# A change to a kernel

A Trainium2 kernel in raw Bass. Each change is traced through the code before it is run; then its result is given, and at the end why.

## The inputs

From the reference program:

~~~python
kernel_name = 'mk_macaron_d2_jaxref_r8_3252b5'
~~~

The reference program's inputs, by name, type and shape:

~~~text
L0_attn_x: float32 [16, 256, 128]
L0_attn_w_qkv: float32 [384, 128]
L0_attn_w_gated: float32 [128, 128]
L0_attn_w_proj: float32 [128, 128]
L0_attn_gn_weight: float32 [128]
L0_attn_gn_bias: float32 [128]
L0_ffn_rW1: float32 [128, 512]
L0_ffn_rb1: float32 [512]
L0_ffn_rW2: float32 [512, 512]
L0_ffn_rb2: float32 [512]
L0_ffn_rW3: float32 [512, 8]
L0_ffn_rb3: float32 [8]
L0_ffn_eW1: float32 [8, 128, 512]
L0_ffn_eb1: float32 [8, 512]
L0_ffn_eW2: float32 [8, 512, 128]
L0_ffn_eb2: float32 [8, 128]
L1_attn_w_qkv: float32 [384, 128]
L1_attn_w_proj: float32 [128, 128]
L1_attn_b_proj: float32 [128]
L1_ffn_wq: float32 [128, 128]
L1_ffn_wk: float32 [128, 128]
L1_ffn_wv: float32 [128, 128]
L1_ffn_wp: float32 [128, 128]
L1_ffn_wo: float32 [128, 128]
L1_ffn_ln1_g: float32 [128]
L1_ffn_ln1_b: float32 [128]
L1_ffn_ln2_g: float32 [128]
L1_ffn_ln2_b: float32 [128]
L1_ffn_sel_w: float32 [128, 32]
L1_ffn_keys: float32 [32, 128, 128]
L1_ffn_values: float32 [32, 128, 128]
~~~

## The kernel

This version passes the check below. Parts that the changes do not touch are left out, as marked.

~~~python
from contextlib import ExitStack
import numpy as np
import concourse.bass as bass
from concourse import mybir
F32 = mybir.dt.float32
F32R = mybir.dt.float32r
BF16 = mybir.dt.bfloat16
U32 = mybir.dt.uint32
ALU = mybir.AluOpType
ACT = mybir.ActivationFunctionType
AX = mybir.AxisListType
P = 128
B, T, C = 16, 256, 128
TT = T // P
H, HD = 16, 8
QUAD = 4
# ... lines 17 to 21 left out
ROWS = 96
# ... lines 23 to 27 left out
        self.psum, self.filled, self.emptied, self.per, self.banks = psum, filled, emptied, per, banks
    def nth(self, item, k):
        return item[0] * self.per + k + 1
    def bank(self, item, k):
        return self.psum[:, (item[1] * self.per + k) % self.banks, :]
# ... lines 33 to 42 left out
    def sb(self, name, shape, dt=F32):
        return self.ctx.enter_context(self.nc.sbuf_tensor(f"{self.tag}_{name}", shape, dt))
# ... lines 45 to 61 left out
def is_first(s, at=0):
    return isinstance(s, int) and s == at
def within(s, first, last):
    return not isinstance(s, int) or first <= s <= last
def before(item, n=1):
# ... lines 67 to 69 left out
def routed_ffn(nc, tag, x_sb, k, w):
    G, GT, NB = B // 2, 4, 2
    S = E0 * CAP
    SW, NW = 2 * CAP, E0 // 2
    W = GT * P
    x_g = x_sb[:, :, :].rearrange("p (g t) c -> p g t c", t=GT)
    with ExitStack() as ctx:
# ... lines 77 to 82 left out
        xt = a.sb("xt", [P, W])
# ... lines 84 to 277 left out
        def _(act):
# ... lines 279 to 288 left out
            def take_x(it):
                act.wait_ge(ra.filled, ra.nth(it, 0))
                nc.scalar.activation(xt_hi[:, :], ra.bank(it, 0), ACT.Copy)
                nc.scalar.activation(xt[:, :], ra.bank(it, 0), ACT.Copy).then_inc(ra.emptied, 1)
# ... lines 293 to 298 left out
            def step(it, inner=False):
# ... lines 300 to 306 left out
                if e:
                    act.wait_ge(ea.filled, ea.nth(e, 0))
                    nc.scalar.activation(xd[:, :, 0, :], ea.bank(e, 0)[:, 0:S].rearrange("p (e s) -> p e s", e=E0),
                                         ACT.Copy).then_inc(ea.emptied, 1)
# ... lines 311 to 330 left out
                if e:
                    act.wait_ge(ea.filled, ea.nth(e, 6))
                    nc.scalar.activation(eos[0:SW, 0, :, :].rearrange("p v c -> p (v c)"), ea.bank(e, 6)[0:SW, :],
                                         ACT.Copy).then_inc(ea.emptied, 1)
                    for t in (0, 2):
                        act.wait_ge(ea.filled, ea.nth(e, 7 + t // 2))
                        nc.scalar.activation(gts[0:SW, t, :, :].rearrange("p v c -> p (v c)"),
                                             ea.bank(e, 7 + t // 2)[0:SW, :], ACT.Copy).then_inc(ea.emptied, 1)
# ... lines 339 to 347 left out
            if w.load is not None:
                for hi, full in ((w.rw1_hi[:, :], w.rw1[:, :]), (w.rw2_hi[:, :, :], w.rw2[:, :, :])):
                    nc.scalar.activation(hi, full, ACT.Copy).then_inc(w.router_hi_ready, 1)
            steps(act, 0, G, step, lead=1, trail=2)
        @block.vector
        def _(dve):
# ... lines 354 to 364 left out
            def ln_apply(it):
                i = it[0]
                dve.wait_ge(ln_rstd, i + 1)
                for t in range(GT):
                    nc.vector.tensor_scalar(xn[:, it[1], t, :], x_g[:, i, t, :], mv[:, t, 0:1], rstd[:, t:t + 1],
                                            ALU.subtract, ALU.mult).then_inc(xn_ready, 1)
# ... lines 371 to 389 left out
            def softmax_divide(it):
# ... lines 391 to 398 left out
                nc.vector.tensor_tensor(sc[:, :, :], ex[:, :, :], den[:, :].unsqueeze(2).to_broadcast([P, GT, E0]),
                                        ALU.mult).then_inc(sc_ready, 1)
# ... lines 401 to 458 left out
            def residual(it):
                dve.wait_ge(ev.filled, ev.nth(it, 9))
                xs = x_g[:, it[0], :, :].rearrange("p t c -> p (t c)")
                nc.vector.scalar_tensor_tensor(xs, ev.bank(it, 9), 0.5, xs, ALU.mult, ALU.add)\
                    .then_inc(ev.emptied, 1)
            def step(it, inner=False):
# ... lines 465 to 467 left out
                if is_first(it[0]):
                    ln_measure(it)
                    ln_apply(it)
                    nc.vector.memset(eos[64:ROWS, :, :, :].rearrange("p b v c -> p (b v c)"), 0.0).then_inc(padded, 1)
                    nc.vector.memset(gts[64:ROWS, :, :, :].rearrange("p t v c -> p (t v c)"), 0.0).then_inc(padded, 1)
                    dve.wait_ge(w.router_loaded, w.router_count)
                    if w.load is not None:
                        for n, (lo, full, hi) in enumerate(((w.rw1_lo[:, :], w.rw1[:, :], w.rw1_hi[:, :]),
# ... lines 476 to 518 left out
                if is_first(it[0]):
# ... lines 520 to 525 left out
        def _(pool):
# ... lines 527 to 531 left out
            def weigh(it):
                pool.wait_ge(d_ready, it[0] + 1)
                nc.gpsimd.tensor_tensor(g[:, it[1], :, :], d[:, it[1], :, :],
                                        sc[:, :, :].rearrange("p t e -> p (t e)").unsqueeze(2)
                                        .to_broadcast([P, GT * E0, CAP]), ALU.mult).then_inc(g_ready, 1)
            def rest_of_x(it):
                pool.wait_ge(ra.emptied, ra.done(it, 0))
                nc.gpsimd.tensor_tensor(xt_lo[:, :], xt[:, :], xt_hi[:, :], ALU.subtract).then_inc(xt_ready, 1)
# ... lines 540 to 544 left out
            def step(it, inner=False):
                s = it[0]
                if is_first(s):
# ... lines 548 to 563 left out
        self.psum, self.filled, self.emptied, self.banks = psum, filled, emptied, banks
# ... lines 565 to 576 left out
    def bank(self, it, name):
        return self.psum[:, self._place(it, name)[1] % self.banks, :]
    def done(self, it, name):
        return self.nth(it, name) + self.banks
class Pipeline:
# ... lines 582 to 589 left out
    def attend(it):
        return before(it, 2) if within(it[0], 2, B + 1) else None
    @staticmethod
    def finish(it):
        return before(it, 3) if within(it[0], 3, B + 2) else None
    @staticmethod
    def run(eng, step):
        steps(eng, 0, Pipeline.LAST, step, lead=3, trail=3)
def heads_of(v):
    def at(vm, par, t):
        whole = vm[:, par, t, :, :]
        return bass.AP(whole.tensor, whole.offset, [list(whole.ap[0]), [C + HD, QUAD], [QUAD * HD, H // QUAD], [1, HD]])
    return at(*v)
STACKED = 16 * 2 * len(RUNS)
def slots_of(part, run, each, n):
    return bass.AP(part.tensor, part.offset, [[each, run], [H * n, HD], [1, H * n]])
def stack_parts(sp, parts, scratch, qs, ks, parts_ready, bounced, stacked, passed, sr):
    def step(it, inner=False):
        i, par = it
        if not is_first(i):
# ... lines 610 to 614 left out
        if not is_first(i) and not is_first(i, 1):
            sp.wait_ge(sr.filled, (i - 1) * H)
            sp.sem_inc(passed, 1)
        sp.wait_ge(bounced, i * 16 + 16)
        for first, run in RUNS:
            for dst, which, part, each in ((qs, 0, QSLOT[first], 0), (ks, 1, 0, 2 * P * T)):
                slots = slots_of(scratch[par, 2 * part + which], run, each, T)
                sp.dma_start(dst[first * HD:(first + run) * HD, par, :, :].rearrange("s h t -> s (h t)"), slots)\
                    .then_inc(stacked, 16)
    steps(sp, 0, B - 1, step, lead=2, trail=2)
# ... lines 625 to 632 stand in the diff
        rope, decay, group = a.sb("rope", [P, 4, T]), a.sb("decay", [P, H, T + P]), a.sb("group", [P, P])
        gnw, gnb = a.sb("gnw", [P, 1]), a.sb("gnb", [P, 1])
        stats, mv = a.sb("stats", [P, TT, 6]), a.sb("mv", [P, TT, 2])
        veps, rstd = a.sb("veps", [P, TT]), a.sb("rstd", [P, TT])
        xn = a.sb("xn", [P, TT, C])
        xt = a.sb("xt", [P, T])
        qp, kp = a.sb("qp", [P, 2, T]), a.sb("kp", [P, 2, T])
        qk, rest = a.sb("qk", [P, 2, T]), a.sb("rest", [P, 2, T])
        parts = a.sb("parts", [P, 2, 3, 2, T], BF16)
        qs, ks = k.qs, k.ks
        scratch = nc.dram_tensor(f"{tag}_scratch", (2, 6, P, T), BF16, kind="Internal").ap()
        vm = a.sb("vm", [P, 2, TT, QUAD, C])
# ... lines 645 to 651 stand in the diff
        yn = a.sb("yn", [P, T])
        gated = a.sb("gated", [P, T])
# ... lines 654 to 660 stand in the diff
         y_veps, y_rstd, ga_ready, nb_ready, yn_ready, gated_ready, x_done, passed, decay_loaded) = [a.sem(n) for n in (
             "loaded", "vm_zero", "ln_stats", "ln_aggr", "ln_veps", "ln_rstd", "xn_ready", "qp_turned", "kp_turned",
             "qk_ready", "part1", "rest1", "part2", "parts_ready", "bounced", "stacked", "eg1", "eg2", "one_ready", "silu_ready",
             "av_done", "y_stats", "y_aggr", "dm_ready", "qv_ready", "y_veps", "y_rstd", "ga_ready", "nb_ready",
# ... lines 665 to 669 left out
        def _(sp):
            for dst, src in ((w0[:, :, :], io["w0"].rearrange("p (n c) -> p n c", c=C)), (rope[:, :, :], io["rope"]),
# ... lines 672 to 674 left out
            sp.dma_start(decay[:, :, :], io["decay"]).then_inc(decay_loaded, 16)
            stack_parts(sp, parts, scratch, qs, ks, parts_ready, bounced, stacked, passed, sr)
        @block.tensor
        def _(pe):
            def fill(it, name):
                pe.wait_ge(desk.emptied, desk.nth(it, name))
                return desk.bank(it, name)
            def attend_scores(it, n):
                h = (n % QUAD) * QUAD + n // QUAD
                pe.wait_ge(sr.emptied, sr.nth(it, n))
                out = sr.bank(it, n)
                nc.tensor.matmul(out[:, 0:T], ks[:, it[1], h, 0:P], qs[:, it[1], h, :], start=True, stop=True)
                nc.tensor.matmul(out[:, T:T + P], ks[:, it[1], h, P:T], qs[:, it[1], h, P:T], start=True,
                                 stop=True).then_inc(sr.filled, 1)
            def attend_values(it, n):
# ... lines 690 to 742 stand in the diff
                    pe.wait_ge(stacked, b[0] * STACKED + STACKED)
                    if not is_first(b[0]) and not is_first(b[0], 1):
                        pe.wait_ge(yn_ready, b[0] - 1)
                for n in range(H):
# ... lines 747 to 757 stand in the diff
        def _(act):
            act.sem_inc(desk.emptied, 2)
            def taken(it, name):
                act.wait_ge(desk.filled, desk.nth(it, name))
# ... lines 762 to 770 stand in the diff
                        act.wait_ge(vm_zero, 1)
                    for t in range(TT):
                        last = nc.scalar.activation(
# ... lines 774 to 779 stand in the diff
                if prep:
                    bank = taken(it, "g")
                    if not is_first(prep[0]):
                        act.wait_ge(silu_ready, prep[0])
                    nc.scalar.activation(gate[:, :], bank[:, 0:T], ACT.Copy)
                    nc.scalar.activation(eg[:, :], bank[:, 0:T], ACT.Exp, scale=-1.0).then_inc(desk.emptied, 1)
                if end:
                    bank = taken(it, "o")
                    if not is_first(end[0]):
                        act.wait_ge(x_done, end[0])
                    nc.scalar.activation(ob[:, :, :].rearrange("p t c -> p (t c)"), bank[:, 0:T], ACT.Copy)\
                        .then_inc(desk.emptied, 1)
                if new:
                    bank = taken(it, "xt")
                    nc.scalar.activation(xt[:, :], bank[:, 0:T], ACT.Copy).then_inc(desk.emptied, 1)
                    for name, dst in (("q", qp), ("k", kp)):
                        bank = taken(it, name)
                        if not is_first(new[0]):
                            act.wait_ge(qk_ready, new[0] * 2)
                        nc.scalar.activation(dst[:, :, :].rearrange("p u t -> p (u t)"), bank, ACT.Copy)\
                            .then_inc(desk.emptied, 1)
            Pipeline.run(act, step)
        @block.vector
        def _(dve):
            dve.sem_inc(sr.emptied, AB)
            nc.vector.memset(one[:, :], 1.0).then_inc(one_ready, 1)
            def turn(it, new, name):
                src, turned, u = (qp, qp_turned, 0) if name == "q" else (kp, kp_turned, 2)
                dve.wait_ge(desk.emptied, desk.done(it, name))
                nc.vector.tensor_tensor(src[:, :, :], src[:, :, :], rope[:, u:u + 2, :], ALU.mult).then_inc(turned, 1)
            def small(it, n):
# ... lines 811 to 828 stand in the diff
                        nc.vector.scalar_tensor_tensor(nb[:, :], mean[:, :], ga[:, 0:1], gnb[:, :], ALU.mult,
                                                       ALU.subtract).then_inc(nb_ready, 1)
                        dve.wait_ge(nb_ready, b + 1)
                        nc.vector.tensor_scalar(yn[:, :], y_ps[:, par, 0:T], ga[:, 0:1], nb[:, 0:1], ALU.mult,
# ... lines 833 to 835 left out
                        nc.vector.tensor_tensor(gated[:, :], yn[:, :], silu[:, par, :], ALU.mult)\
                            .then_inc(gated_ready, 1)
                if prep:
                    b, par = prep
                    if n == 1:
                        if not is_first(b) and not is_first(b, 1):
                            dve.wait_ge(bounced, b * 16 - 16)
                        dve.wait_ge(qk_ready, b * 2 + 2)
                        nc.vector.tensor_copy(parts[:, par, 0, :, :], qk[:, :, :]).then_inc(part1, 1)
# ... lines 845 to 856 stand in the diff
                        nc.vector.memset(k.idle, 0.0)
# ... lines 858 to 864 stand in the diff
                                                    ALU.subtract, ALU.mult).then_inc(xn_ready, 1)
                        if is_first(b):
                            nc.vector.memset(vm[:, :, :, :, :].rearrange("p a b c d -> p (a b c d)"), 0.0)\
                                .then_inc(vm_zero, 1)
                            dve.wait_ge(loaded, LOADS)
                    if n == 14:
                        turn(it, new, "q")
                    if n == 15:
                        turn(it, new, "k")
# ... lines 874 to 889 stand in the diff
                    small(it, n)
            dve.wait_ge(k.loaded, k.loaded_count)
            Pipeline.run(dve, step)
        @block.gpsimd
        def _(pool):
            def step(it, inner=False):
                new, prep, end = Pipeline.start(it), Pipeline.prepare(it), Pipeline.finish(it)
                if prep:
                    b, par = prep
                    pool.wait_ge(part1, b + 1)
                    nc.gpsimd.tensor_tensor(rest[:, :, :], qk[:, :, :], parts[:, par, 0, :, :], ALU.subtract)\
# ... lines 901 to 904 left out
                if end:
                    b = end[0]
                    pool.wait_ge(desk.emptied, desk.done(it, "gv"))
# ... lines 908 to 911 left out
                if new:
                    b = new[0]
# ... lines 914 to 917 left out
                if prep:
                    b, par = prep
# ... lines 920 to 922 left out
                if end:
                    b = end[0]
                    pool.wait_ge(desk.emptied, desk.done(it, "o"))
                    nc.gpsimd.tensor_tensor(x_b[:, b, :, :], x_b[:, b, :, :], ob[:, :, :], ALU.add).then_inc(x_done, 1)
                if prep:
                    b, par = prep
                    pool.wait_ge(eg2, b + 1)
                    if not is_first(b) and not is_first(b, 1):
                        pool.wait_ge(gated_ready, b - 1)
                    nc.gpsimd.tensor_tensor(silu[:, par, :], gate[:, :], eg[:, :], ALU.mult).then_inc(silu_ready, 1)
                if new:
                    b = new[0]
                    for u, (src, turned) in enumerate(((qp, qp_turned), (kp, kp_turned))):
                        pool.wait_ge(turned, b + 1)
                        nc.gpsimd.tensor_tensor(qk[:, u, :], src[:, 0, :], src[:, 1, :], ALU.add).then_inc(qk_ready, 1)
            pool.wait_ge(k.loaded, k.loaded_count)
            pool.wait_ge(one_ready, 1)
            Pipeline.run(pool, step)
def head_at(hs):
    return (hs % QUAD) * QUAD + hs // QUAD
def positions_weights(nc, a, io, w):
    w.selw, w.ln = a.sb("selw", [P, E1]), a.sb("ln", [P, 4])
    w.ws = a.sb("ws", [ROWS, 2, H, C], BF16)
# ... lines 946 to 949 left out
    def load(sp):
# ... lines 951 to 957 left out
        for first, run in RUNS:
            for u in range(2):
                sp.dma_start(w.ws[first * HD:(first + run) * HD, u, :, :].rearrange("s h f -> s (h f)"),
# ... lines 961 to 992 left out
def softmax_attention(nc, tag, x_sb, k, io, w=None, x2t_all=None, gates=None):
    rel = w is not None
    x_b = x_sb[:, :, :].rearrange("p (b t) c -> p b t c", t=TT)
    SB = 2 if rel else 4
    NR, RRS, AHEAD, RAW = 16, 8, 5, 4
    TURN = 2 if rel else 3
    VALUES = TURN + 5
    with ExitStack() as ctx:
# ... lines 1001 to 1004 left out
        xn, xt = a.sb("xn", [P, TT, C]), a.sb("xt", [P, T])
        qk, rest = a.sb("qk", [P, 2, T]), a.sb("rest", [P, 2, T])
        parts = a.sb("parts", [P, 2, 3, 2, T], BF16)
        qs, ks = k.qs, k.ks
        scratch = nc.dram_tensor(f"{tag}_scratch", (2, 6, P, T), BF16, kind="Internal").ap()
        vm = a.sb("vm", [P, 2, TT, QUAD, C])
        nm = a.sb("nm", [P, SB, 2])
        zs = a.sb("zs", [P, 2, TT, H])
        pr = a.sb("pr", [P, 4, 2, T])
        pts = a.sb("pts", [P, 2, TT, QUAD, T])
        rz, rz8, rzb = a.sb("rz", [P, TT, H]), a.sb("rz8", [P, TT, H, HD]), a.sb("rzb", [P, T])
        yn, ob = a.sb("yn", [P, T]), a.sb("ob", [P, TT, C])
        if rel:
# ... lines 1018 to 1027 left out
            x2s = xt
# ... lines 1029 to 1033 left out
        sr = Ring(a.ps("sr", [P, SB, 512]), a.sem("sr_filled"), a.sem("sr_emptied"), NR, SB)
        tr = [Ring(a.ps(f"tr{e}", [P, 1, 512]), a.sem(f"tr{e}_filled"), a.sem(f"tr{e}_emptied"), NR // 2, 1)
              for e in range(2)]
        y_ps = a.ps("y", [P, 512])
        desk = Desk(a.ps("desk", [P, 1, 512]), a.sem("desk_filled"), a.sem("desk_emptied"),
                    [("rz", 3), ("v", 1), ("o", 3)] + ([("x2t", 3), ("sel", 3)] if rel else []) +
                    [("xt", 0), ("qk", 0)], 1)
        if rel:
            ur = Ring(a.ps("ur", [P, 2, 512]), a.sem("ur_filled"), a.sem("ur_emptied"), H, 2)
        names = ("loaded wq_scaled vm_zero ln_stats ln_aggr ln_veps ln_rstd xn_ready part1 rest1 part2 parts_ready "
                 "bounced stacked passed nm_ready av_done rz_ready rz8_ready yn_ready bias_added x_done").split()
        (loaded, wq_scaled, vm_zero, ln_stats, ln_aggr, ln_veps, ln_rstd, xn_ready, part1, rest1, part2, parts_ready,
         bounced, stacked, passed, nm_ready, av_done, rz_ready, rz8_ready, yn_ready, bias_added, x_done) = [
# ... lines 1047 to 1053 left out
        attend, finish, prep, new = Pipeline.attend, Pipeline.finish, Pipeline.prepare, Pipeline.start
        def turning(it, n):
            if n >= TURN:
                return (attend(it), n - TURN)
            return (finish(it), NR - TURN + n)
        def relating(it, n, ahead=AHEAD):
            if n + ahead < NR:
# ... lines 1061 to 1067 stand in the diff
        @block.sync
        def _(sp):
            sp.dma_start(wq[:, :, :], io["w4" if rel else "w5"].rearrange("p (n c) -> p n c", c=C)).then_inc(loaded, 16)
            sp.dma_start(wo[:, :], io["w4p" if rel else "w5p"]).then_inc(loaded, 16)
            if rel:
# ... lines 1073 to 1079 left out
            stack_parts(sp, parts, scratch, qs, ks, parts_ready, bounced, stacked, passed, sr)
        @block.tensor
        def _(pe):
            def fill(it, name):
                pe.wait_ge(desk.emptied, desk.nth(it, name))
                return desk.bank(it, name)
            def relate(b, hs):
# ... lines 1087 to 1091 left out
                for u in range(2):
                    mm = nc.tensor.matmul(out[:, u * T:(u + 1) * T], w.ws[:, u, h, :], qs[:, b[1], h, :],
                                          start=True, stop=True)
                mm.then_inc(ur.filled, 1)
            def scores(b, n):
                r, jj, t = n // QUAD, n // 2 % 2, n % 2
                pe.wait_ge(sr.emptied, sr.nth(b, n))
                if rel and t == 0:
                    pe.wait_ge(rr_lo_ready, b[0] * H + n + 2)
                for x in range(2):
                    h = (2 * jj + x) * QUAD + r
                    out = sr.bank(b, n)[:, x * T:(x + 1) * T]
                    mm = nc.tensor.matmul(out, qs[:, b[1], h, t * P:(t + 1) * P], ks[:, b[1], h, :],
                                          start=True, stop=not rel)
                    if rel:
                        at = (slice(None), (n - t + x) % RRS, slice(t * P, (t + 1) * P))
# ... lines 1108 to 1110 left out
                mm.then_inc(sr.filled, 1)
            def turn_round(b, n):
                ring = tr[n % 2]
                pe.wait_ge(ring.emptied, ring.nth(b, n // 2))
                pe.wait_ge(sr.emptied, sr.done(b, n))
# ... lines 1116 to 1121 left out
            def values(b, r):
# ... lines 1123 to 1126 left out
                for st in range(TT):
                    for j in range(QUAD):
                        q = slice(j * QUAD * HD, (j + 1) * QUAD * HD)
                        mm = nc.tensor.matmul(y_ps[q, 0:T], vm[:, b[1], st, r, q], pts[:, r % 2, st, j, :],
                                              start=(r == 0 and st == 0), stop=(r == QUAD - 1 and st == TT - 1),
                                              skip_group_check=True)
                mm.then_inc(av_done, 1)
            def small(it, n):
                b, e = new(it), finish(it)
                if n == 3 and e:
                    pe.wait_ge(rz8_ready, e[0] + 1)
                    out = fill(it, "rz")
# ... lines 1139 to 1142 left out
                if n == VALUES - 3 and prep(it):
                    out = fill(it, "v")
                    for t in range(TT):
                        mm = nc.tensor.matmul(out[:, t * P:(t + 1) * P], xt[:, t * P:(t + 1) * P], wq[:, 2, :],
                                              start=True, stop=True)
                    mm.then_inc(desk.filled, 1)
                if n == VALUES - 1 and e:
                    out = fill(it, "o")
# ... lines 1151 to 1155 left out
                if rel and n == 10 and e:
                    out = fill(it, "x2t")
# ... lines 1158 to 1161 left out
                if rel and n == 12 and e:
                    out = fill(it, "sel")
# ... lines 1164 to 1167 left out
                if n == 13 and b:
                    pe.wait_ge(xn_ready, b[0] * TT + TT)
                    out = fill(it, "xt")
# ... lines 1171 to 1173 left out
                if n == 15 and b:
                    if is_first(b[0]):
                        pe.wait_ge(loaded, LOADS)
                        pe.wait_ge(wq_scaled, 1)
                    out = fill(it, "qk")
                    for u in range(2):
                        mm = nc.tensor.matmul(out[:, u * T:(u + 1) * T], wq[:, u, :], xt[:, :], start=True, stop=True)
                    mm.then_inc(desk.filled, 1)
            def step(it, inner=False):
                if attend(it) and is_first(attend(it)[0]):
# ... lines 1184 to 1186 left out
                for n in range(NR):
# ... lines 1188 to 1192 left out
                    if attend(it):
                        if n == 0 and not rel:
                            pe.wait_ge(stacked, attend(it)[0] * STACKED + STACKED)
                        scores(attend(it), n)
# ... lines 1197 to 1199 left out
                    for r in range(QUAD):
                        at = VALUES + r * QUAD
                        if n == at and attend(it):
                            values(attend(it), r)
                        if n == at - NR and finish(it):
                            values(finish(it), r)
            pe.wait_ge(k.loaded, k.loaded_count)
            Pipeline.run(pe, step)
        def take_turned(eng, b, n, copy):
# ... lines 1209 to 1211 left out
            if n % QUAD < 2 and (r >= 2 or later_than(b, 1)):
                eng.wait_ge(av_done, b[0] * QUAD + r - 1)
# ... lines 1214 to 1216 left out
        def _(act):
            act.sem_inc(desk.emptied, 1)
            act.sem_inc(tr[1].emptied, 1)
            act.sem_inc(sr.emptied, SB)
            def copy(dst, src_):
                return nc.scalar.activation(dst, src_, ACT.Copy)
            def taken(it, name):
                act.wait_ge(desk.filled, desk.nth(it, name))
                return desk.bank(it, name)
            def exponentials(b, n):
# ... lines 1227 to 1232 left out
                for x in range(2):
                    h = head_at(hs + x)
                    last = nc.scalar.activation(pr[:, n % 4, x, :], sr.bank(b, n)[:, x * T:(x + 1) * T], ACT.Exp,
                                                bias=nm[:, n % SB, x:x + 1], accum_out=zs[:, b[1], t, h:h + 1])
                last.then_inc(sr.emptied, 1)
            def small(it, n):
# ... lines 1239 to 1242 left out
                if n == VALUES - 3 and p:
# ... lines 1244 to 1246 left out
                    if not is_first(p[0]) and not is_first(p[0], 1):
                        act.wait_ge(av_done, (p[0] - 1) * QUAD)
# ... lines 1249 to 1277 left out
                if n == 15 and b:
# ... lines 1279 to 1281 left out
                    copy(qk[:, :, :].rearrange("p u t -> p (u t)"), bank).then_inc(desk.emptied, 1)
            def round_terms(b, hs):
                act.wait_ge(rr_ready, b[0] * H + hs + 1)
                if hs % 2 == 0 and (hs >= RRS or later_than(b, 1)):
                    act.wait_ge(sr.filled, b[0] * NR + hs + 2 - RRS)
                nc.scalar.activation(rr_hi[:, hs % RRS, :], rr[:, hs % RAW, :], ACT.Copy).then_inc(rr_hi_ready, 1)
# ... lines 1288 to 1303 left out
        def _(dve):
# ... lines 1305 to 1315 left out
            def normalise(dst, value, mv_, rstd_, ready):
                for t in range(TT):
                    nc.vector.tensor_scalar(dst(t), value(t), mv_[:, t, 0:1], rstd_[:, t:t + 1], ALU.subtract,
                                            ALU.mult).then_inc(ready, 1)
            def once():
# ... lines 1321 to 1323 left out
                nc.vector.memset(vm[:, :, :, :, :].rearrange("p a b c d -> p (a b c d)"), 0.0).then_inc(vm_zero, 1)
# ... lines 1325 to 1328 left out
            def maxima(b, n):
                dve.wait_ge(sr.filled, sr.nth(b, n))
                nc.vector.tensor_reduce(nm[:, n % SB, :], sr.bank(b, n).rearrange("p (x s) -> p x s", x=2), AX.X,
                                        ALU.max, negate=True).then_inc(nm_ready, 1)
            def rotate(b, hs):
                dve.wait_ge(ur.filled, ur.nth(b, hs))
                if hs >= 2 or later_than(b, 1):
                    dve.wait_ge(rr_ready, b[0] * H + hs - 1)
                nc.vector.tensor_tensor(tmp[:, hs % 2, :, :], ur.bank(b, hs).rearrange("p (u t) -> p u t", u=2),
                                        turn[:, :, :], ALU.mult).then_inc(ur.emptied, 1)
# ... lines 1339 to 1376 left out
            def small(it, n):
                b, p, e = new(it), prep(it), finish(it)
                if e:
                    i, par = e
                    if n == 1:
                        dve.wait_ge(sr.emptied, sr.done(e, NR - 1))
# ... lines 1383 to 1386 left out
                    if n == VALUES - 3:
                        dve.wait_ge(av_done, (i + 1) * QUAD)
                        dve.wait_ge(desk.emptied, desk.done(it, "rz"))
                        nc.vector.tensor_tensor(yn[:, :], y_ps[:, 0:T], rzb[:, :], ALU.mult).then_inc(yn_ready, 1)
# ... lines 1391 to 1403 left out
                if p:
                    i, par = p
                    if n == 1:
                        if not is_first(i) and not is_first(i, 1):
                            dve.wait_ge(bounced, i * 16 - 16)
                        dve.wait_ge(desk.emptied, desk.done(before(it), "qk"))
                        nc.vector.tensor_copy(parts[:, par, 0, :, :], qk[:, :, :]).then_inc(part1, 1)
# ... lines 1411 to 1445 left out
        def _(pool):
# ... lines 1447 to 1451 left out
            def add_forms(b, hs):
                if hs >= RAW or later_than(b, 1):
                    pool.wait_ge(rr_lo_ready, b[0] * H + hs + 1 - RAW)
# ... lines 1455 to 1457 left out
            def rest_of_terms(b, hs):
                pool.wait_ge(rr_hi_ready, b[0] * H + hs + 1)
                nc.gpsimd.tensor_tensor(rr_lo[:, hs % RRS, :], rr[:, hs % RAW, :], rr_hi[:, hs % RRS, :], ALU.subtract)\
                    .then_inc(rr_lo_ready, 1)
            def small(it, n):
                b, p, e = new(it), prep(it), finish(it)
                if p:
                    i, par = p
                    if n == 1:
                        pool.wait_ge(part1, i + 1)
                        nc.gpsimd.tensor_tensor(rest[:, :, :], qk[:, :, :], parts[:, par, 0, :, :], ALU.subtract)\
# ... lines 1469 to 1501 left out
            Pipeline.run(pool, step)
def mixture(nc, tag, x_sb, k, w, x2t, gates):
    G, GT = 8, 4
    HB, OB = 4, 4
    LAG = 2
    CHUNK = 8
    with ExitStack() as ctx:
# ... lines 1509 to 1523 left out
        def _(pe):
            def hidden(it, e):
                g, par = it
                if is_first(g) and e % CHUNK == 0:
# ... lines 1528 to 1543 left out
            def step(it, inner=False):
                for e in range(E1 + LAG):
                    if e < E1:
                        hidden(it, e)
                    if e >= LAG:
                        output(it, e - LAG)
            steps(pe, 0, G - 1, step)
        @block.scalar
        def _(act):
            act.sem_inc(hr.emptied, HB)
            def split_x(it):
                nc.scalar.activation(x_hi[:, it[1], :], x2_g[:, it[0], :], ACT.Copy).then_inc(x_hi_ready, 1)
# ... lines 1556 to 1563 left out
            for c in range(0, E1, CHUNK):
                nc.scalar.activation(keys_hi[:, c:c + CHUNK, :], w.keys[:, c:c + CHUNK, :], ACT.Copy)\
# ... lines 1566 to 1568 left out
        def _(dve):
            dve.sem_inc(our.emptied, OB)
            def step(it, inner=False):
# ... lines 1572 to 1574 left out
                for e in range(E1):
                    dve.wait_ge(our.filled, our.nth(it, e))
                    for t in range(GT):
                        out = our.bank(it, e)[:, t * P:(t + 1) * P]
                        if e == 0:
                            last = nc.vector.tensor_scalar(acc[:, t, :], out, gg[:, t, e:e + 1], None, ALU.mult)
                        else:
                            if t == 0:
                                dve.wait_ge(our.emptied, our.done(it, e - 1))
                            last = nc.vector.scalar_tensor_tensor(acc[:, t, :], out, gg[:, t, e:e + 1], acc[:, t, :],
                                                                  ALU.mult, ALU.add)
                    last.then_inc(our.emptied, 1)
                dve.wait_ge(our.emptied, our.done(it, E1 - 1))
                nc.vector.scalar_tensor_tensor(x_g[:, g, :, :], acc[:, :, :], 0.5, x_g[:, g, :, :], ALU.mult, ALU.add)
            dve.wait_ge(w.experts_loaded, w.experts_count)
            for n, c in enumerate(range(0, E1, CHUNK)):
# ... lines 1591 to 1604 left out
def constants(nc, a, cst):
# ... lines 1606 to 1618 left out
    k.qs, k.ks = a.sb("qs", [ROWS, 2, H, T], BF16), a.sb("ks", [ROWS, 2, H, T], BF16)
    return k
def load_x(nc, k, x, x_sb, ws):
    with ExitStack() as ctx:
        a = Pool_(nc, ctx, "load")
        x_in, table_in, zeroed = a.sem("x_in"), a.sem("table_in"), a.sem("zeroed")
# ... lines 1625 to 1630 left out
        @block.vector
        def _(dve):
            nc.vector.memset(k.ones_bf, 1.0).then_inc(k.loaded, 1)
            nc.vector.memset(k.eps, EPS).then_inc(k.loaded, 1)
            nc.vector.memset(k.minus_half, -0.5).then_inc(k.loaded, 1)
# ... lines 1636 to 1651 stand in the diff
        stored = a.sem("stored")
        block = ctx.enter_context(nc.Block())
        @block.sync
        def _(sp):
            sp.dma_start(out.rearrange("b (t p) c -> p (b t) c", p=P), x_sb[:, :, :]).then_inc(stored, 16)
# ... lines 1657 to 1684 left out
def program(nc, io, stages=(1, 2, 3, 4, 5, 6)):
    with ExitStack() as ctx:
# ... lines 1687 to 1691 left out
        load_x(nc, k, io["x"], x_sb, w.ws)
# ... lines 1693 to 1711 left out
def shape_tables():
# ... lines 1713 to 1721 left out
    rope = np.repeat(rope.transpose(2, 0, 1), H, 0)
    gamma = 1.0 - 2.0 ** (-5.0 - np.arange(H))
    diff = np.arange(T)[None, :] - np.arange(P)[:, None]
    decay = np.where(diff[:, None, :] >= 0, gamma[None, :, None] ** np.maximum(diff, 0)[:, None, :], 0.0)
    decay = np.concatenate([decay, decay[:, :, 0:P]], 2) * HD ** -0.5
    group = np.kron(np.eye(H), np.full((HD, HD), 1.0 / HD))
# ... lines 1728 to 1732 left out
    return {"cst": f(cst), "rope": f(rope), "decay": f(decay), "group": f(group), "pe": f(pe), "turn": f(turn)}
def layouts(v):
    v = {n: np.asarray(a) for n, a in v.items()}
    swap = np.arange(C) ^ 1
    dh = np.arange(C).reshape(H, HD).T.reshape(-1)
# ... lines 1738 to 1740 left out
    out = {
# ... lines 1742 to 1748 left out
        "w0": np.concatenate([qkv0[0][dh].T, qkv0[0][swap][dh].T, qkv0[1][dh].T, qkv0[1][swap][dh].T, v["L0_attn_w_gated"].T,
# ... lines 1750 to 1771 left out
~~~

## The check

Each version is built for the chip and then run in the instruction-level simulator with its race detector on. The run must end, and the outputs must be finite and agree with the reference within bounds. A version can fail by a data race, a semaphore race, a deadlock, NaN or inf, wrong values, a read of memory that it has not written, or a refusal by the build. The simulator fills memory that was never written with NaN and refuses most reads of bytes that still belong to an earlier tile.

## Change 1, to the kernel above

~~~diff
--- before.py
+++ after.py
@@ -625,8 +625,8 @@
     sp.wait_ge(stacked, B * STACKED)
 def retention(nc, tag, x_sb, k, io):
     x_b = x_sb[:, :, :].rearrange("p (b t) c -> p b t c", t=TT)
-    AB = 4
-    LAG = 2
+    AB, DECAYED = 4, 8
+    LAG = 3
     with ExitStack() as ctx:
         a = Pool_(nc, ctx, tag)
         w0, wp = a.sb("w0", [P, 6, C]), a.sb("wp", [P, C])
@@ -645,7 +645,7 @@
         one = a.sb("one", [P, 1])
         gate, eg = a.sb("gate", [P, T]), a.sb("eg", [P, T])
         silu = a.sb("silu", [P, 2, T])
-        att = a.sb("att", [P, AB, T + P])
+        att = a.sb("att", [P, DECAYED, T + P])
         ystats, ymv = a.sb("ystats", [P, 6]), a.sb("ymv", [P, 2])
         mean, dmean, qv, var = [a.sb(n, [P, 1]) for n in ("mean", "dmean", "qv", "var")]
         veps_y, rstd_y, ga, nb = [a.sb(n, [P, 1]) for n in ("veps_y", "rstd_y", "ga", "nb")]
@@ -654,7 +654,7 @@
         ob = a.sb("ob", [P, TT, C])
         y_ps = a.ps("y", [P, 2, 512])
         desk = Desk(a.ps("desk", [P, 2, 512]), a.sem("desk_filled"), a.sem("desk_emptied"),
-                    [("gm", 3), ("v", 1), ("gv", 3), ("g", 1), ("o", 3), ("xt", 0), ("q", 0), ("k", 0)], 2)
+                    [("v", 1), ("gm", 3), ("g", 1), ("gv", 3), ("o", 3), ("xt", 0), ("q", 0), ("k", 0)], 2)
         sr = Ring(a.ps("sr", [P, AB, 512]), a.sem("sr_filled"), a.sem("sr_emptied"), H, AB)
         (loaded, vm_zero, ln_stats, ln_aggr, ln_veps, ln_rstd, xn_ready, qp_turned, kp_turned, qk_ready, part1, rest1,
          part2, parts_ready, bounced, stacked, eg1, eg2, one_ready, silu_ready, av_done, y_stats, y_aggr, dm_ready, qv_ready,
@@ -690,53 +690,53 @@
                 r, j = n // QUAD, n % QUAD
                 q = slice(j * QUAD * HD, (j + 1) * QUAD * HD)
                 pe.wait_ge(sr.emptied, sr.done(it, n))
-                nc.tensor.matmul(y_ps[q, it[1], 0:T], vm[:, it[1], 0, r, q], att[:, n % AB, 0:T],
+                nc.tensor.matmul(y_ps[q, it[1], 0:T], vm[:, it[1], 0, r, q], att[:, n % DECAYED, 0:T],
                                  start=(r == 0), stop=False, skip_group_check=True)
-                nc.tensor.matmul(y_ps[q, it[1], P:T], vm[:, it[1], 1, r, q], att[:, n % AB, T:T + P],
+                nc.tensor.matmul(y_ps[q, it[1], P:T], vm[:, it[1], 1, r, q], att[:, n % DECAYED, T:T + P],
                                  start=False, stop=(r == QUAD - 1), skip_group_check=True).then_inc(av_done, 1)
             def small(it, n):
                 new, prep, end = Pipeline.start(it), Pipeline.prepare(it), Pipeline.finish(it)
-                if n == 1 and end:
+                if n == 5 and end:
                     pe.wait_ge(y_aggr, end[0] + 1)
                     nc.tensor.matmul(fill(it, "gm")[:, 0:1], group[:, :], ymv[:, 0:1], start=True, stop=True)\
                         .then_inc(desk.filled, 1)
-                if n == 2 and prep:
+                if n == 4 and prep:
                     out = fill(it, "v")
                     for t in range(TT):
                         mm = nc.tensor.matmul(out[:, t * P:(t + 1) * P], xt[:, t * P:(t + 1) * P], w0[:, 5, :],
                                               start=True, stop=True)
                     mm.then_inc(desk.filled, 1)
-                if n == 4 and end:
+                if n == 8 and end:
                     pe.wait_ge(qv_ready, end[0] + 1)
                     nc.tensor.matmul(fill(it, "gv")[:, 0:1], group[:, :], qv[:, :], start=True, stop=True)\
                         .then_inc(desk.filled, 1)
-                if n == 6 and prep:
+                if n == 7 and prep:
                     nc.tensor.matmul(fill(it, "g")[:, 0:T], w0[:, 4, :], xt[:, :], start=True, stop=True)\
                         .then_inc(desk.filled, 1)
-                if n == 9 and end:
+                if n == 12 and end:
                     out = fill(it, "o")
                     pe.wait_ge(gated_ready, end[0] + 1)
                     for t in range(TT):
                         mm = nc.tensor.matmul(out[:, t * P:(t + 1) * P], gated[:, t * P:(t + 1) * P], wp[:, :],
                                               start=True, stop=True)
                     mm.then_inc(desk.filled, 1)
-                if n == 11 and new:
+                if n == 13 and new:
                     pe.wait_ge(xn_ready, new[0] * TT + TT)
                     out = fill(it, "xt")
                     for t in range(TT):
                         mm = nc.tensor.transpose(out[:, t * P:(t + 1) * P], xn[:, t, :], k.ident)
                     mm.then_inc(desk.filled, 1)
-                if n in (13, 14) and new:
+                if n in (14, 15) and new:
                     if is_first(new[0]):
                         pe.wait_ge(loaded, LOADS)
                     pe.wait_ge(desk.emptied, desk.done(it, "xt"))
-                    out = fill(it, "qk"[n - 13])
+                    out = fill(it, "qk"[n - 14])
                     for u in range(2):
-                        mm = nc.tensor.matmul(out[:, u * T:(u + 1) * T], w0[:, 2 * (n - 13) + u, :], xt[:, :],
+                        mm = nc.tensor.matmul(out[:, u * T:(u + 1) * T], w0[:, 2 * (n - 14) + u, :], xt[:, :],
                                               start=True, stop=True)
                     mm.then_inc(desk.filled, 1)
             def step(it, inner=False):
-                b = Pipeline.attend(it)
+                b, end = Pipeline.attend(it), Pipeline.finish(it)
                 if b:
                     if is_first(b[0]):
                         pe.wait_ge(vm_zero, 1)
@@ -747,11 +747,10 @@
                     small(it, n)
                     if b:
                         attend_scores(b, n)
-                        if n >= LAG:
-                            attend_values(b, n - LAG)
-                if b:
-                    for n in range(H - LAG, H):
-                        attend_values(b, n)
+                    if n >= LAG and b:
+                        attend_values(b, n - LAG)
+                    if n < LAG and end:
+                        attend_values(end, H + n - LAG)
             pe.wait_ge(k.loaded, k.loaded_count)
             Pipeline.run(pe, step)
         @block.scalar
@@ -762,9 +761,6 @@
                 return desk.bank(it, name)
             def step(it, inner=False):
                 new, prep, end = Pipeline.start(it), Pipeline.prepare(it), Pipeline.finish(it)
-                if end:
-                    bank = taken(it, "gm")
-                    nc.scalar.activation(mean[:, :], bank[:, 0:1], ACT.Copy).then_inc(desk.emptied, 1)
                 if prep:
                     bank = taken(it, "v")
                     if is_first(prep[0]):
@@ -774,6 +770,9 @@
                             heads_of((vm, prep[1], t)),
                             bank[:, t * P:(t + 1) * P].rearrange("p (j r d) -> p r j d", r=QUAD, d=HD), ACT.Copy)
                     last.then_inc(desk.emptied, 1)
+                if end:
+                    bank = taken(it, "gm")
+                    nc.scalar.activation(mean[:, :], bank[:, 0:1], ACT.Copy).then_inc(desk.emptied, 1)
                 if end:
                     bank = taken(it, "gv")
                     nc.scalar.activation(var[:, :], bank[:, 0:1], ACT.Copy).then_inc(desk.emptied, 1)
@@ -811,18 +810,19 @@
                 new, prep, end = Pipeline.start(it), Pipeline.prepare(it), Pipeline.finish(it)
                 if end:
                     b, par = end
-                    if n == 0:
+                    if n == 3:
+                        dve.wait_ge(av_done, b * H + H)
                         nc.vector.bn_stats(ystats[:, :], y_ps[:, par, 0:T]).then_inc(y_stats, 1)
                         dve.wait_ge(y_stats, b + 1)
                         nc.vector.memset(k.idle, 0.0)
                         nc.vector.bn_aggr(ymv[:, :], ystats[:, :]).then_inc(y_aggr, 1)
-                    if n == 2:
+                    if n == 6:
                         dve.wait_ge(desk.emptied, desk.done(it, "gm"))
                         nc.vector.tensor_tensor(dmean[:, :], ymv[:, 0:1], mean[:, :], ALU.subtract).then_inc(dm_ready, 1)
                         dve.wait_ge(dm_ready, b + 1)
                         nc.vector.scalar_tensor_tensor(qv[:, :], dmean[:, :], dmean[:, 0:1], ymv[:, 1:2], ALU.mult,
                                                        ALU.add).then_inc(qv_ready, 1)
-                    if n == 7:
+                    if n == 10:
                         dve.wait_ge(y_rstd, b + 1)
                         nc.vector.tensor_tensor(ga[:, :], rstd_y[:, :], gnw[:, :], ALU.mult).then_inc(ga_ready, 1)
                         dve.wait_ge(ga_ready, b + 1)
@@ -845,12 +845,12 @@
                     if n == 3:
                         dve.wait_ge(rest1, b + 1)
                         nc.vector.tensor_copy(parts[:, par, 1, :, :], rest[:, :, :]).then_inc(part2, 1)
-                    if n == 10:
+                    if n == 12:
                         dve.wait_ge(eg1, b + 1)
                         nc.vector.reciprocal(eg[:, :], eg[:, :]).then_inc(eg2, 1)
                 if new:
                     b = new[0]
-                    if n == 5:
+                    if n == 6:
                         for t in range(TT):
                             nc.vector.bn_stats(stats[:, t, :], x_b[:, b, t, :]).then_inc(ln_stats, 1)
                         dve.wait_ge(ln_stats, b * TT + TT)
@@ -858,7 +858,7 @@
                         for t in range(TT):
                             last = nc.vector.bn_aggr(mv[:, t, :], stats[:, t, :])
                         last.then_inc(ln_aggr, 1)
-                    if n == 8:
+                    if n == 11:
                         dve.wait_ge(ln_rstd, b + 1)
                         for t in range(TT):
                             nc.vector.tensor_scalar(xn[:, t, :], x_b[:, b, t, :], mv[:, t, 0:1], rstd[:, t:t + 1],
@@ -874,16 +874,14 @@
             def decayed(b, n):
                 h = (n % QUAD) * QUAD + n // QUAD
                 dve.wait_ge(sr.filled, sr.nth(b, n))
-                if not (is_first(b[0]) and n < AB):
-                    dve.wait_ge(av_done, b[0] * H + n - AB + 1)
-                nc.vector.tensor_tensor(att[:, n % AB, :], sr.bank(b, n)[:, 0:T + P], decay[:, h, :], ALU.mult)\
+                if not (is_first(b[0]) and n < DECAYED):
+                    dve.wait_ge(av_done, b[0] * H + n - DECAYED + 1)
+                nc.vector.tensor_tensor(att[:, n % DECAYED, :], sr.bank(b, n)[:, 0:T + P], decay[:, h, :], ALU.mult)\
                     .then_inc(sr.emptied, 1)
             def step(it, inner=False):
                 b, end = Pipeline.attend(it), Pipeline.finish(it)
                 if b and is_first(b[0]):
                     dve.wait_ge(decay_loaded, 16)
-                if end:
-                    dve.wait_ge(av_done, end[0] * H + H)
                 for n in range(H):
                     if b:
                         decayed(b, n)
@@ -1061,7 +1059,7 @@
                 return (attend(it), n + ahead)
             return (prep(it), n + ahead - NR)
         def acts(n):
-            return rel or n % 2 == 1
+            return rel or (n % 2 == 1 and n % 4 != 3)
         def later_than(b, first):
             return not isinstance(b[0], int) or b[0] >= first
         LOADS = 16 * (4 if rel else 3)
@@ -1636,16 +1634,13 @@
             dve.wait_ge(table_in, 16)
             nc.vector.tensor_copy(k.tri_bf, k.table[:, P:2 * P]).then_inc(k.loaded, 1)
             dve.sem_inc(k.loaded, 1)
-            for rows in (slice(32, 64), slice(64, ROWS)):
-                nc.vector.memset(k.qs[rows, :, :, :].rearrange("p a h t -> p (a h t)"), 0.0)
+            for tile, rows in ((k.qs, slice(32, 64)), (k.qs, slice(64, ROWS)), (k.ks, slice(32, 64))):
+                nc.vector.memset(tile[rows, :, :, :].rearrange("p a h t -> p (a h t)"), 0.0)
         @block.gpsimd
         def _(pool):
-            for n, tile in enumerate((ws, k.ks)):
-                for m, rows in enumerate((slice(32, 64), slice(64, ROWS))):
-                    if n or m:
-                        pool.wait_ge(zeroed, 2 * n + m)
-                    nc.gpsimd.memset(tile[rows, :, :, :].rearrange("p a h t -> p (a h t)"), 0.0).then_inc(zeroed, 1)
-            pool.wait_ge(zeroed, 4)
+            for n, (tile, rows) in enumerate(((ws, slice(32, 64)), (ws, slice(64, ROWS)), (k.ks, slice(64, ROWS)))):
+                nc.gpsimd.memset(tile[rows, :, :, :].rearrange("p a h t -> p (a h t)"), 0.0).then_inc(zeroed, 1)
+                pool.wait_ge(zeroed, n + 1)
 def store_x(nc, x_sb, out):
     with ExitStack() as ctx:
         a = Pool_(nc, ctx, "store")
~~~

### Trace

1. The diff, hunk by hunk.
- Constants: `DECAYED` = 8 is new; `LAG` goes from 2 to 3.
- `att` grows from 4 to 8 slots of T+P fp32.
- `Desk` order becomes v, gm, g, gv, o, xt, q, k over 2 banks.
- PE: `att` index is `n % DECAYED`. `small` slots become v 4, gm 5, g 7, gv 8, o 12, xt 13, q 14, k 15. The last three `attend_values` of a batch move into the next step, n = 0..2.
- ACT: the `gm` take moves behind `v`.
- DVE: the y statistics move to n=3 with the `av_done` wait, and the rest to 6, 10, 12, 6, 11. `decayed` uses 8 slots; the wait at step head is gone.
- `acts(n)`: without `rel`, n%4==3 goes from ACT to DVE.
- `load_x`: DVE clears `ks[32:64]`; Pool does three memsets with `zeroed` 1..3.

2. `att` slots. Global score index is g = 16b+n, and 16 is a multiple of 8, so g and g-8 share a slot. `decayed` waits `av_done >= b*H + n - 8 + 1`, that is g-7 increments, covering value g-8. For b=0, n=8 this is 1. For b=1, n=0 it is 9, value 8 of batch 0. For b=15, n=15 it is 248. Are the increments still in g order? At step s, PE issues values 13, 14, 15 of `end` at n=0, 1, 2 and value 0 of `b` at n=3. The order holds, and matmuls complete in program order by the Trainium skill's TensorE page. The slots are safe.

3. Are all 16 values issued once? In-step n=3..15 gives indices 0..12; the next step gives `H + n - LAG` = 13, 14, 15. In step 2 there is no `end`. In step 18 there is no `b`, yet `if n < LAG and end` still runs, so batch 15 is finished.

4. `y_ps`. At step s, `end` = s-3 and `b` = s-2 have opposite parity, hence different banks. PE writes bank `b` from n=3 after waiting `yn_ready >= b-1`, which covers batch b-2, the bank's last reader. DVE reads the `end` bank only after `av_done >= 16*end+16`. `start=(r == 0)` occurs once per quadrant for n=0..3, before the accumulating ones, so the PSUM page's zero-region rule is kept.

5. `vm`. `prep` = s-1 has the parity of `end` = s-3. Can ACT overwrite `vm` while PE still reads it for values 13..15? ACT writes after `taken(it, "v")`. That fill is PE's n==4 matmul, behind the reads at n=0..2, and PE completes in order. This explains v at 4, and the overwrite is ordered.

6. Desk order against ACT order. PE fills v, gm, g, gv. ACT takes v, gm, then the context block `gv`, and only then `g`. That disagrees with the desk list. Number a middle step's places 0..7 and count takes in the step. The third take is gv, yet count 3 is what `fill(it, "o")` (place 4, g's bank) waits for. Could PE overwrite g while ACT reads it?

7. Follow that. After `fill`, PE waits `gated_ready >= end+1` before its matmul. `gated` is computed from `yn`, which needs `y_rstd`, whose Pool chain starts with `pool.wait_ge(desk.emptied, desk.done(it, "gv"))`. `done` adds the two banks, so it demands four takes: v, gm, gv and g. Pool's intermediate lines are left out, but the printed wait opens that branch. The g increment sits on the Exp, the second of ACT's two reads. Hence o is written after g is read.

8. Does anyone consume `eg` on the count for g alone (three takes)? Pool's `prep` lines for `eg1` are left out, but they follow the printed gv wait in Pool program order, and that already needs four takes. In steps 1 and 2 there is no `end`, so ACT takes v then g in desk order. In steps 17 and 18 there is no g. xt (place 5, gv's bank) needs four takes, both banks released. The mismatch is harmless on every step.

9. Does it deadlock? g's fill needs only v taken; gv's needs v and gm plus `qv_ready`. `qv_ready` is DVE n=6, after `done(it, "gm")` = two takes. PE reaches n=8 needing `decayed` up to 4 or so. ACT's g waits `silu_ready >= prep`, from the previous step. DVE n=3 needs value 15 of `end`, PE n=2, whose score was decayed in the previous step. DVE n=10 needs `y_rstd`; PE passes n=11 needing `decayed` 8. PE n=12 waits for `gated`. Its block is partly unseen, but the visible block is the n=10 one.

10. Late part: DVE n=11 writes `xn`, waiting on Pool's `ln_rstd`; `ln_aggr` came at n=6. PE n=13 waits `xn_ready`. DVE n=12 waits `eg1`, needing g only. Pool then waits o (PE n=12, already cleared by DVE n=10) and `eg2`. `turn` q at DVE n=14 needs PE's n=14 fill, which comes before scores 14; `turn` k at 15 likewise. No cycle appears.

11. Reused operands. ACT writes `xt` after the n=13 transpose, behind PE's v and g reads at 4 and 7. `gated` is rewritten at n=10: in step 18, DVE has already waited `sr.filled` for scores 12..15 of step 17, which PE issued after o. `ymv` and `qv` are rewritten after waits for gm and `y_rstd` of the earlier step.

12. `acts` in the second attention. Ring `tr[1]` is now emptied by ACT for m%4==1 and DVE for m%4==3. Can a wait be met by the wrong increment? The ring has one bank: PE waits for each emptying before the next fill, and the taker needs that fill, so increments alternate strictly. `take_turned` waits on `av_done` only for `n % QUAD < 2`; m=3 on DVE follows m=0 on DVE, whose wait covers the same r. m=1 on ACT waits itself. The dispatch and filled-wait lines are left out; PSUM reads are legal for VectorE.

13. `load_x`. `ws` and `ks[64:96]` are cleared with waits 1, 2, 3. Whether the left-out lines wait for `zeroed` 4 is not visible. `ks[32:64]` on DVE follows the same route as `qs`: the DMA into both waits `bounced`, which depends on DVE's later `part1` and `part2`. All rows 32..95 of each tile stay covered. `att` adds 6144 bytes; the total cannot be formed from what is printed.

14. Weighing. The riskiest access is PE's o matmul into g's bank with the take order reversed, closed by Pool's `desk.done(it, "gv")` wait and PE's `gated_ready` wait. The `vm` rewrite is closed by the v fill at n==4. What remains is unseen lines and space. The forecast is that the version passes.

Verdict before the run: it passes the check (chance of passing: 82 in 100).

### Result

The version passed the check.

## Why change 1 passed

A near version failed with a data race:

~~~text
RaceCondition: Single-core race (core 0)
READ(r2_xt) without proper synchronization with prior op WRITE(r2_xt) which is Activation instruction #291, but this READ is only synchronized with Activation instructions through #290.
Prior Instruction I-3398 : ACT Activation wait:S[r2_desk_filled]>=18 out=[dt.float32@r2_xt_set:[[256, 128], [1, 256]]] in=[dt.float32@r2_desk_set+512:[[1024, 128], [1, 256]], 0, 1, 0] func=ActivationFunctionType.Copy  update:S[r2_desk_emptied]++1
[cut]
~~~

From that version to this one (the hunks that bear on the fault; 10 others are left out):

~~~diff
--- before.py
+++ after.py
@@ -655,5 +655,5 @@
         y_ps = a.ps("y", [P, 2, 512])
         desk = Desk(a.ps("desk", [P, 2, 512]), a.sem("desk_filled"), a.sem("desk_emptied"),
-                    [("v", 1), ("gm", 3), ("gv", 3), ("g", 1), ("xt", 0), ("o", 3), ("q", 0), ("k", 0)], 2)
+                    [("v", 1), ("gm", 3), ("g", 1), ("gv", 3), ("o", 3), ("xt", 0), ("q", 0), ("k", 0)], 2)
         sr = Ring(a.ps("sr", [P, AB, 512]), a.sem("sr_filled"), a.sem("sr_emptied"), H, AB)
         (loaded, vm_zero, ln_stats, ln_aggr, ln_veps, ln_rstd, xn_ready, qp_turned, kp_turned, qk_ready, part1, rest1,
@@ -721,5 +721,5 @@
                                               start=True, stop=True)
                     mm.then_inc(desk.filled, 1)
-                if n == 11 and new:
+                if n == 13 and new:
                     pe.wait_ge(xn_ready, new[0] * TT + TT)
                     out = fill(it, "xt")
~~~

`desk.emptied` only counts takes. `desk.done(it, name)` therefore covers the take of that name only if ACT takes it no later than its place in the desk list, or another wait covers the gap. Here ACT takes "o" before "xt", and the list reads `("o", 3), ("xt", 0)`, so `pe.wait_ge(desk.emptied, desk.done(it, "xt"))` before the q matmul needs the xt copy itself.

The near version listed `("xt", 0), ("o", 3)`. Its steps 0 to 2 fill 3+5+5 = 13 names. In step 3, xt is fill 18, which matches `wait:S[r2_desk_filled]>=18` and bank +512. `done` asked for 18+2 = 20. With 2 starting credits, 17 takes before step 3's pair leaves and the o take make 18, so 20 is reached before xt is copied. The message says the same: synchronized through #290 (likely the o copy), with the write at #291. The counting rule comes from the code; the missing order comes from the message.

One mismatch remains: the list has g before gv, but ACT takes gv first. Place 4 ("o") needs three takes and could pass with g unread. PE's `gated_ready` wait, reached through `y_rstd` and Pool's `desk.done(it, "gv")`, which needs four takes, closes it; the `y_rstd` link in Pool is left out. The chip was not run.

The trace in hindsight. Steps 6 to 8 decided it: they compared desk order with ACT order, found the g/gv swap and counted its takes correctly. They never tested PE's `done(it, "xt")` wait, the place where the near version broke; step 8 covers only the fill of xt. False: step 10, "DVE n=12 waits `eg1`, needing g only", conflicts with step 8; in steps with both `end` and `prep`, Pool reaches it likely behind the gv wait, four takes. The place of `eg1` in step 8, the `y_rstd` link in step 7, `take_turned` in step 12 and the `zeroed` users in step 13 rest on left-out lines. The pass settles, for the simulator, the space, the `zeroed` count and the absence of deadlock.

To carry over. When a change reorders the names sharing one counted semaphore, compare the list with the consumer's order for each `done` wait, and for every swapped pair find a further wait that covers the missing take.
